# A change to a kernel

A Trainium2 kernel in raw Bass. Each change is traced through the code before it is run; then its result is given, and at the end why.

## The inputs

From the reference program:

~~~python
kernel_name = 'mk_flamingo_gated_d1_seqx_r8_808dc8'
~~~

The reference program's inputs, by name, type and shape:

~~~text
x: float32 [2, 512, 128]
ctx_1024: float32 [2, 32, 128]
g_xattn: float32 [1]
g_ffn: float32 [1]
L0_xattn_Wq: float32 [128, 128]
L0_xattn_bq: float32 [128]
L0_xattn_Wk: float32 [128, 128]
L0_xattn_bk: float32 [128]
L0_xattn_Wv: float32 [128, 128]
L0_xattn_bv: float32 [128]
L0_xattn_Wo: float32 [128, 128]
L0_ffn_Wg: float32 [8, 128]
L0_ffn_W1: float32 [8, 128, 512]
L0_ffn_b1: float32 [8, 512]
L0_ffn_W2: float32 [8, 512, 128]
L0_ffn_b2: float32 [8, 128]
~~~

## The kernel

This version passes the check below. Parts that the changes do not touch are left out, as marked.

~~~python
from contextlib import ExitStack
import concourse.bass as bass
from concourse import mybir
ALU = mybir.AluOpType
ACT = mybir.ActivationFunctionType
AX = mybir.AxisListType
F32 = mybir.dt.float32
F16 = mybir.dt.float16
BF16 = mybir.dt.bfloat16
LN_EPS = 1e-5
K_SCALE = 16.0
P_LOG_SCALE = 5.545177444479562
# ... lines 13 to 16 left out
W_SCALE = 256.0
H_SCALE = 16.0
MASKED = -3.0e38
def gated_block(nc, x, ctx_in, g_xattn, g_ffn, Wq, bq, Wk, bk, Wv, bv, Wo, Wg, W1, b1, W2, b2, out):
    B, N, D = x.shape
    M = ctx_in.shape[1]
    H = 16
    HD = D // H
    E, _, I = W1.shape
    P = 128
    T = N // P
    G = H * M // P
    HG = H // G
    C = I // P
    VC = HG * HD + HG
    BIAS_ROWS = 33
    MAX_ROWS = 32 + H
    GATE_ROWS = 32 + E
    assert (B, N, D, M, E, I) == (2, 512, 128, 32, 8, 512)
    R_WG, R_B1, R_BQ, R_BK = 0, E, E + E * C, E + E * C + 1
    R_ALL = R_BK + 1
    S = B * E
    with ExitStack() as stack:
        def sb(name, shape, dt):
            return stack.enter_context(nc.sbuf_tensor(name, shape, dt))
        def sem(name):
            return stack.enter_context(nc.semaphore(name))
        bank = [stack.enter_context(nc.psum_tensor(f"bank{i}", [P, 512], F32)) for i in range(8)]
        ones = sb("ones", [P, P], F32)
        ident = sb("ident", [P, P], F32)
        ident_b = sb("ident_b", [P, P], BF16)
        ones33 = sb("ones33", [BIAS_ROWS, P], F16)
        head_mask = sb("head_mask", [P, H], F32)
# ... lines 50 to 56 stand in the diff
        wkvo = sb("wkvo", [P, 3, D], F32)
        wq_sb = sb("wq_sb", [P, D], F32)
        smalls = sb("smalls", [R_ALL, D], F32)
        bv_row = sb("bv_row", [1, D], F32)
        g_row = sb("g_row", [1, 2], F32)
        b2_sb = sb("b2_sb", [GATE_ROWS, D], F32)
        wT = sb("wT", [P, 3, D], F32)
        ctxT = sb("ctxT", [P, B * M], F32)
        ctxT4 = sb("ctxT4", [P, B, HG, M], F32)
        smallT = sb("smallT", [P, R_ALL], F32)
        bq33 = sb("bq33", [P, BIAS_ROWS], F32)
        tanh_g = sb("tanh_g", [P, 2], F32)
        half_gate = sb("half_gate", [P, 2], F32)
        b2_hi = sb("b2_hi", [GATE_ROWS, D], F16)
        b2_lo = sb("b2_lo", [GATE_ROWS, D], F16)
        wo32 = sb("wo32", [P, D], F32)
        wo_hi = sb("wo_hi", [P, D], F16)
        wo_lo = sb("wo_lo", [P, D], F16)
        kT = sb("kT", [P, B, M], F32)
        k_bd = sb("k_bd", [P, B, H, M], F32)
        kq_hi = sb("kq_hi", [P, B, H * M], F16)
        kq_lo = sb("kq_lo", [P, B, H * M], F16)
        bias33 = sb("bias33", [BIAS_ROWS, B, H * M], F16)
        bias_col = sb("bias_col", [P, B, G], F32)
        v32 = sb("v32", [P, B, D], F32)
        vr = sb("vr", [P, B, G, VC], F16)
        v_lo = sb("v_lo", [P, B, G, HG * HD], F16)
# ... lines 84 to 89 left out
        x_hi = sb("x_hi", [P, B, N], F16)
        x_lo = sb("x_lo", [P, B, N], F16)
        maxes = sb("maxes", [P, B, T, H], F32)
        max_hl = sb("max_hl", [P, B, T, MAX_ROWS], BF16)
        maxT = sb("maxT", [MAX_ROWS, B, N], BF16)
        p32 = sb("p32", [P, B, G, N], F32)
        p_hi = sb("p_hi", [P, B, G, N], F16)
        p_lo = sb("p_lo", [P, B, G, N], F16)
        r_den = sb("r_den", [P, B, T, G, HG], F32)
        o32 = xln
        o_hi = sb("o_hi", [P, B, N], F16)
        o_lo = sb("o_lo", [P, B, N], F16)
        x1 = sb("x1", [P, B, T, D], F32)
        zln = xln
        zT = k_bd[:, :, :, :].rearrange("p b h m -> p b (h m)")
        z_hi = sb("z_hi", [P, B, N], F16)
        z_lo = sb("z_lo", [P, B, N], F16)
# ... lines 107 to 119 left out
        gates_hl = sb("gates_hl", [P, B, T, GATE_ROWS], F16)
        gatesT = sb("gatesT", [GATE_ROWS, B, N], F16)
        w_scale = sb("w_scale", [P, I], F32)
        unit = sb("unit", [P, I], F32)
        raw1 = sb("raw1", [P, E, I], F32)
        raw2 = sb("raw2", [P, E, C * D], F32)
        w1_hi = sb("w1_hi", [P, E * I], F16)
# ... lines 127 to 133 stand in the diff
        gated = sb("gated", [P, 2, N], F32)
        accT = sb("accT", [P, B, N], F32)
        out_sb = xln
        ld_x = [sem(f"ld_x{b}") for b in range(B)]
# ... lines 138 to 142 left out
        consts, pool_step, w_step = (sem(n) for n in ("consts", "pool_step", "w_step"))
        wkT_ps, wT_ps, smallT_ps, kT_ps, v_ps, g_ps = (
            sem(n) for n in ("wkT_ps", "wT_ps", "smallT_ps", "kT_ps", "v_ps", "g_ps"))
        ident_done, head_mask_done, bq33_zero, wkT_done, ctxT4_done = (
            sem(n) for n in ("ident_done", "head_mask_done", "bq33_zero", "wkT_done", "ctxT4_done"))
        wT_done, ctxT_done, smallT_done, bq33_done, tanh_done = (
            sem(n) for n in ("wT_done", "ctxT_done", "smallT_done", "bq33_done", "tanh_done"))
        kT_done, kbd_done, kq_ps, bias_row_ps, bias_col_ps = (
            sem(n) for n in ("kT_done", "kbd_done", "kq_ps", "bias_row_ps", "bias_col_ps"))
        kq_hi_done, kq_lo_done, bias_row_done, bias_col_done, v_done, wo_done = (
            sem(n) for n in ("kq_hi_done", "kq_lo_done", "bias_row_done", "bias_col_done", "v_done", "wo_done"))
        dve_step = sem("dve_step")
        xln_done, xT_ps, x_hi_done, x_lo_done = (sem(n) for n in ("xln_done", "xT_ps", "x_hi_done", "x_lo_done"))
        var_done, rstd_done = sem("var_done"), sem("rstd_done")
        scores_ps, max_done, max_split, maxT_ps, maxT_done = (
            sem(n) for n in ("scores_ps", "max_done", "max_split", "maxT_ps", "maxT_done"))
# ... lines 159 to 162 left out
        zln_done, zT_ps, zT_done, z_hi_done, z_lo_done = (
            sem(n) for n in ("zln_done", "zT_ps", "zT_done", "z_hi_done", "z_lo_done"))
# ... lines 165 to 167 left out
        b2_done, b2_ps, acc_begun, gate_ps, gate_done = (
            sem(n) for n in ("b2_done", "b2_ps", "acc_begun", "gate_ps", "gate_done"))
        w1_split, w2_split = sem("w1_split"), sem("w2_split")
        up_ps, gelu_done, hi_dve, hi_act, h_split, down_ps, gated_done, acc_done = (
            sem(n) for n in ("up_ps", "gelu_done", "hi_dve", "hi_act", "h_split", "down_ps", "gated_done", "acc_done"))
# ... lines 173 to 176 left out
        w2_dram = W2.rearrange("e (c p) d -> p e c d", p=P)
        wT_bank = bank[3][:, 0:D].rearrange("p (w d) -> p w d", w=1)
        wvoT_bank = bank[5][:, 0:2 * D].rearrange("p (w d) -> p w d", w=2)
        ctxT_bank = bank[1][:, 0:B * M]
# ... lines 181 to 189 stand in the diff
        scoresT_bank = [bank[4], bank[5]]
        maxT_bank = [bank[7], bank[6]]
        pv_bank = [bank[0], bank[1]]
        oT_bank = [bank[6], bank[0]]
        attn_bank = [bank[7], bank[1]]
        zT_bank = [bank[6], bank[0]]
# ... lines 196 to 202 stand in the diff
        block = stack.enter_context(nc.Block())
        def part(start, size):
            return slice(start, start + size) if isinstance(start, int) else bass.ds(start, size)
        @block.sync
        def _(sp):
# ... lines 208 to 212 left out
            for e in range(E):
                sp.dma_start(raw1[:, e, :], W1[e]).then_inc(ld_w[e], 16)
# ... lines 215 to 224 left out
        def _(pool):
            gp = nc.gpsimd
            gp.memset(ones[:, :], 1.0).then_inc(pool_step, 1)
            pool.wait_ge(pool_step, 1)
            gp.affine_select(out=ident[:, :], in_=ones[:, :], pattern=[[-1, P]], compare_op=ALU.is_equal, fill=0.0,
                             base=0, channel_multiplier=1).then_inc(ident_done, 1)
            gp.memset(bq33[:, :], 0.0).then_inc(bq33_zero, 1)
            gp.memset(head_mask[:, :], K_SCALE * HD ** -0.5).then_inc(pool_step, 1)
            gp.memset(neg_half[:, :], -0.5).then_inc(pool_step, 1)
            pool.wait_ge(pool_step, 3)
            gp.affine_select(out=head_mask[:, :], in_=head_mask[:, :], pattern=[[-HD, H]], compare_op=ALU.is_ge,
                             fill=0.0, base=0, channel_multiplier=1).then_inc(pool_step, 1)
            pool.wait_ge(pool_step, 4)
            gp.affine_select(out=head_mask[:, :], in_=head_mask[:, :], pattern=[[HD, H]], compare_op=ALU.is_ge,
                             fill=0.0, base=HD - 1, channel_multiplier=-1).then_inc(head_mask_done, 1)
            def rstd_of(n):
                pool.wait_ge(var_done, n + 1)
                gp.tensor_tensor(rstd[:, n % B, :], var_eps[:, n % B, :], neg_half[:, :],
                                 ALU.pow).then_inc(rstd_done, 1)
# ... lines 244 to 264 stand in the diff
            gp.affine_select(out=ident_b[:, :], in_=ones[:, :], pattern=[[-1, P]], compare_op=ALU.is_equal, fill=0.0,
                             base=0, channel_multiplier=1).then_inc(consts, 1)
            gp.affine_select(out=ident_h[:, :], in_=ones[:, :], pattern=[[-1, P]], compare_op=ALU.is_equal, fill=0.0,
                             base=0, channel_multiplier=1).then_inc(consts, 1)
            gp.memset(gates_hl[:, :, :, :], 0.0).then_inc(consts, 1)
            gp.memset(b2_hi[:, :], 0.0).then_inc(consts, 1)
            gp.memset(b2_lo[:, :], 0.0).then_inc(consts, 1)
            gp.iota(expert_no[:, :, :], [[0, T], [1, E]], base=0, channel_multiplier=0,
                    allow_small_or_imprecise_dtypes=True).then_inc(consts, 1)
            gp.memset(w_scale[:, :], W_SCALE).then_inc(pool_step, 1)
            gp.memset(unit[:, :], 1.0).then_inc(pool_step, 1)
            pool.wait_ge(pool_step, 12)
            def split_weights(e):
                pool.wait_ge(ld_w[e], 32)
                for n, (raw, hi, lo, done) in enumerate(((raw1, w1_hi, w1_lo, w1_split),
# ... lines 280 to 296 stand in the diff
                    s = E + 2 * pair + k
                    pool.wait_ge(acc_done, s)
                    pool.wait_ge(gated_done, s + 1)
                    gp.tensor_tensor(accT[:, 1, :], accT[:, 1, :], gated[:, k, :], ALU.add).then_inc(acc_done, 1)
        @block.scalar
        def _(act):
            ac = nc.scalar
# ... lines 304 to 312 left out
            def high_half(dst, src, ready, value, done):
                act.wait_ge(ready, value)
                ac.copy(dst, src).then_inc(done, 1)
            def x_high(b):
# ... lines 317 to 322 stand in the diff
            def exponentials(b, g):
                act.wait_ge(scoresT_ps, b * G + g + 1)
                ac.activation(p32[:, b, g, :], scoresT_bank[g % 2][:, :], ACT.Exp, bias=bias_col[:, b, g:g + 1],
                              scale=1.0 / K_SCALE).then_inc(exp_done, 1)
            def p_high(b, g):
                act.wait_ge(exp_done, b * G + g + 1)
                ac.copy(p_hi[:, b, g, :], p32[:, b, g, :]).then_inc(p_hi_done, 1)
            def o_high(b):
                high_half(o_hi[:, b, :], oT_bank[b][:, :], oT_ps, b + 1, o_hi_done)
            def z_high(b):
                high_half(z_hi[:, b, :], zT_bank[b][:, :], zT_ps, b + 1, z_hi_done)
                act.wait_ge(z_lo_done, b + 1)
                ac.copy(zT[:, b, :], zT_bank[b][:, :]).then_inc(zT_done, 1)
            def router_tanh(b):
                act.wait_ge(gap_done, b + 1)
                ac.activation(th[:, b, :], gap[:, b, :], ACT.Tanh, scale=0.5).then_inc(th_done, 1)
# ... lines 339 to 351 stand in the diff
                for c in range(C):
                    act.wait_ge(up_ps, C * s + c + 1)
                    act.wait_ge(smallT_done, 1)
                    ac.activation(h32[k][:, c, :], up_bank[c][:, :], ACT.Gelu, bias=smallT[:, part(R_B1 + e * C + c, 1)],
                                  scale=1.0 / W_SCALE).then_inc(gelu_done, 1)
                if not isinstance(s, int) or s >= 2:
                    act.wait_ge(down_ps, s - 1)
                act.wait_ge(gelu_done, C * s + C)
                ac.activation(h_hi[:, k, 2:4, :], h32[k][:, 2:4, :], ACT.Copy, scale=H_SCALE).then_inc(hi_act, 1)
            act.wait_ge(wkT_ps, 1)
            ac.copy(wT[:, 0, :], wT_bank[:, 0, :]).then_inc(wkT_done, 1)
            act.wait_ge(kT_ps, 1)
            act.wait_ge(smallT_done, 1)
            ac.activation(kT[:, :, :], kT_bank.rearrange("p (b m) -> p b m", b=B), ACT.Identity,
                          bias=smallT[:, R_BK:R_BK + 1]).then_inc(kT_done, 1)
            x_high(0)
            kq_high(0)
            act.wait_ge(wT_ps, 1)
# ... lines 370 to 416 stand in the diff
            def product(out_, a_hi, a_lo, b_hi, b_lo, start=True, stop=True):
                te.matmul(out_, a_hi, b_hi, start=start, stop=False, skip_group_check=True)
                te.matmul(out_, a_hi, b_lo, start=False, stop=False, skip_group_check=True)
                return te.matmul(out_, a_lo, b_hi, start=False, stop=stop, skip_group_check=True)
            def transpose_x(b):
                pe.wait_ge(xln_done, b + 1)
                for t in range(T):
                    t_ = te.transpose(xT_bank[b][:, t * P:(t + 1) * P], xln[:, b, t, :], ident[:, :])
                t_.then_inc(xT_ps, 1)
            def keys(b):
                pe.wait_ge(kbd_done, b + 1)
                te.matmul(kq_bank[b][:, :], wq_sb[:, :], k_bd[:, b].rearrange("p h m -> p (h m)"), start=True,
                          stop=True).then_inc(kq_ps, 1)
                te.matmul(bias_row_bank[b][0:BIAS_ROWS, :], bq33[:, :], k_bd[:, b].rearrange("p h m -> p (h m)"),
                          start=True, stop=True).then_inc(bias_row_ps, 1)
            def scores(b, *tiles):
                for t in tiles:
                    if t == 0:
                        pe.wait_ge(x_hi_done, b + 1)
                        pe.wait_ge(x_lo_done, b + 1)
                        pe.wait_ge(kq_hi_done, b + 1)
                        pe.wait_ge(kq_lo_done, b + 1)
                        pe.wait_ge(bias_row_done, b + 1)
                    n = b * T + t
                    if n >= 2:
                        pe.wait_ge(max_done, n - 1)
                    rows = slice(t * P, (t + 1) * P)
                    product(scores_bank[n % 2][:, :], x_hi[:, b, rows], x_lo[:, b, rows], kq_hi[:, b, :],
# ... lines 445 to 450 stand in the diff
                    t_ = te.transpose(maxT_bank[b][0:MAX_ROWS, t * P // 2:(t + 1) * P // 2].bitcast(BF16),
                                      max_hl[:, b, t, :], ident_b[:, :])
                t_.then_inc(maxT_ps, 1)
            def scores_transposed(b, *groups):
                for g in groups:
                    n = b * G + g
                    if g == 0:
                        pe.wait_ge(maxT_done, b + 1)
                    if n >= 2:
                        pe.wait_ge(exp_done, n - 1)
                    rows = slice(g * P, (g + 1) * P)
                    product(scoresT_bank[n % 2][:, :], kq_hi[:, b, rows], kq_lo[:, b, rows], x_hi[:, b, :],
                            x_lo[:, b, :], stop=False)
                    te.matmul(scoresT_bank[n % 2][:, :], neg_sel[:, g].rearrange("p h m -> p (h m)"), maxT[:, b, :],
                              start=False, stop=True, skip_group_check=True).then_inc(scoresT_ps, 1)
            def values(b):
                pe.wait_ge(p_hi_done, (b + 1) * G)
                pe.wait_ge(p_lo_done, (b + 1) * G)
                for half in range(2):
                    for u in range(2):
                        t = 2 * half + u
                        rows = slice(t * P, (t + 1) * P)
                        for g in range(G):
                            at = (u * G + g) * VC
                            first = u == 0 and g == 0
                            last = u == 1 and g == G - 1
                            full = pv_bank[half][:, at:at + VC]
                            te.matmul(full, p_hi[:, b, g, rows], vr[:, b, g, :], start=first, stop=False,
                                      skip_group_check=True)
                            te.matmul(full[:, 0:HG * HD], p_hi[:, b, g, rows], v_lo[:, b, g, :], start=False,
                                      stop=False, skip_group_check=True)
                            t_ = te.matmul(full, p_lo[:, b, g, rows], vr[:, b, g, :], start=False, stop=last,
                                           skip_group_check=True)
                    t_.then_inc(pv_ps, 1)
            def transpose_o(b):
                for t in range(T):
                    if t % 2 == 0:
                        pe.wait_ge(o_done, 2 * b + t // 2 + 1)
                    t_ = te.transpose(oT_bank[b][:, t * P:(t + 1) * P], o32[:, b, t, :], ident[:, :])
                t_.then_inc(oT_ps, 1)
            def attention_out(b):
                pe.wait_ge(o_hi_done, b + 1)
                pe.wait_ge(o_lo_done, b + 1)
                for t in range(T):
                    rows = slice(t * P, (t + 1) * P)
                    t_ = product(attn_bank[b][:, rows], o_hi[:, b, rows], o_lo[:, b, rows], wo_hi[:, :], wo_lo[:, :],
                                 start=(t == 0), stop=(t == T - 1))
                t_.then_inc(attn_ps, 1)
            def transpose_z(b):
                pe.wait_ge(zln_done, b + 1)
                for t in range(T):
                    t_ = te.transpose(zT_bank[b][:, t * P:(t + 1) * P], zln[:, b, t, :], ident[:, :])
                t_.then_inc(zT_ps, 1)
            def router(b):
                pe.wait_ge(zT_done, b + 1)
                for t in range(T):
                    t_ = te.matmul(logits_bank[b][:, t * E:(t + 1) * E], zT[:, b, t * P:(t + 1) * P],
                                   smallT[:, R_WG:R_WG + E], start=True, stop=True)
                t_.then_inc(logits_ps, 1)
            def transpose_gates(b):
                pe.wait_ge(gates_done, b + 1)
                pe.wait_ge(z_lo_done, b + 1)
                for t in range(T):
# ... lines 514 to 530 stand in the diff
                        pe.wait_ge(gelu_done, C * s - C + c + 1)
                    cols = part(e * I + c * P, P)
                    product(up_bank[c][:, :], w1_hi[:, cols], w1_lo[:, cols], z_hi[:, b, :],
                            z_lo[:, b, :]).then_inc(up_ps, 1)
            def down(s, e, k):
                if not isinstance(s, int) or s >= 2:
                    pe.wait_ge(gated_done, s - 1)
                for c in range(C):
                    if c % 2 == 0:
                        pe.wait_ge(h_split, 2 * s + c // 2 + 1)
                    cols = part(e * C * D + c * D, D)
                    t_ = product(down_bank[k][:, :], w2_hi[:, cols], w2_lo[:, cols], h_hi[:, k, c, :], h_lo[:, k, c, :],
                                 start=(c == 0), stop=(c == C - 1))
                t_.then_inc(down_ps, 1)
            def up0(e):
                pe.wait_ge(w1_split, e + 1)
                up(e, 0, e)
            def down0(e):
                pe.wait_ge(w2_split, e + 1)
# ... lines 550 to 556 stand in the diff
            pe.wait_ge(ident_done, 1)
            pe.wait_ge(ld_wk, 16)
            te.transpose(wT_bank[:, 0, :], wkvo[:, 0, :], ident[:, :]).then_inc(wkT_ps, 1)
            pe.wait_ge(ld_ctx, 16)
            te.transpose(ctxT_bank, ctx_sb[:, :], ident[0:B * M, 0:B * M])
            pe.wait_ge(ld_small, 64)
            te.transpose(smallT_bank, smalls[:, :], ident[0:R_ALL, 0:R_ALL]).then_inc(smallT_ps, 1)
            pe.wait_ge(wkT_done, 1)
            pe.wait_ge(ctxT_done, 1)
            te.matmul(kT_bank, wT[:, 0, :], ctxT[:, :], start=True, stop=True).then_inc(kT_ps, 1)
# ... lines 567 to 569 left out
            keys(0)
            pe.wait_ge(ld_wvo, 32)
            for w in range(1, 3):
                t_ = te.transpose(wvoT_bank[:, w - 1, :], wkvo[:, w, :], ident[:, :])
            t_.then_inc(wT_ps, 1)
            pe.wait_ge(ld_rows, 48)
            pe.wait_ge(wT_done, 1)
            te.matmul(g_bank, ones[0:1, :], g_row[:, :], start=True, stop=True).then_inc(g_ps, 1)
# ... lines 578 to 605 stand in the diff
            scores(1, 2)
            transpose_o(0)
# ... lines 608 to 663 stand in the diff
        def _(dve):
            ve = nc.vector
            count = [0]
# ... lines 667 to 678 left out
            def normalise(dst, src, b, value, done):
                dve.wait_ge(rstd_done, value)
                for t in range(T):
                    i_ = ve.tensor_scalar(dst[:, b, t, :], src[:, b, t, :], moments[:, b, t, 0:1],
                                          rstd[:, b, t:t + 1], ALU.subtract, ALU.mult)
                i_.then_inc(done, 1)
            def apart(b):
                ve.tensor_tensor(k_bd[:, b], kT[:, b, :].unsqueeze(1).to_broadcast([P, H, M]),
                                 head_mask[:, :].unsqueeze(2).to_broadcast([P, H, M]), ALU.mult).then_inc(kbd_done, 1)
# ... lines 688 to 690 left out
            def x_low(b):
                low_half(x_lo[:, b, :], xT_bank[b][:, :], x_hi[:, b, :], x_hi_done, b + 1).then_inc(x_lo_done, 1)
            def keys_low(b):
                low_half(kq_lo[:, b, :], kq_bank[b][:, :], kq_hi[:, b, :], kq_hi_done, b + 1).then_inc(kq_lo_done, 1)
                dve.wait_ge(bias_row_ps, b + 1)
                link(ve.tensor_copy(bias33[:, b, :], bias_row_bank[b][0:BIAS_ROWS, :]))
                ve.tensor_tensor(bias33[32:33, b, :], bias_row_bank[b][32:33, :], bias33[32:33, b, :],
                                 ALU.subtract).then_inc(bias_row_done, 1)
            def maxima(b, *tiles):
                for t in tiles:
                    n = b * T + t
                    dve.wait_ge(scores_ps, n + 1)
                    ve.tensor_reduce(maxes[:, b, t, :], scores_bank[n % 2][:, :].rearrange("p (h m) -> p h m", h=H),
                                     AX.X, ALU.max).then_inc(max_done, 1)
            def split_maxima(b):
                dve.wait_ge(max_done, T * (b + 1))
# ... lines 707 to 709 left out
            def values():
                dve.wait_ge(v_ps, 1)
                for b in range(B):
                    link(ve.tensor_tensor(
                        v32[:, b, :].rearrange("p (g h d) -> p (g h) d", g=G, h=HG),
                        v_bank[:, b, :].rearrange("p (g h d) -> p (g h) d", g=G, h=HG),
                        group_mask[:, :, :].rearrange("p g h -> p (g h)").unsqueeze(2).to_broadcast([P, H, HD]),
                        ALU.mult))
                    v_ = v32[:, b, :].rearrange("p (g c) -> p g c", g=G)
                    ve.tensor_scalar(vr[:, b, :, HG * HD:VC], group_mask[:, :, :], 1.0 / O_SCALE, None, ALU.mult)
                    link(ve.tensor_copy(vr[:, b, :, 0:HG * HD], v_))
                    i_ = ve.tensor_tensor(v_lo[:, b, :, :], v_, vr[:, b, :, 0:HG * HD], ALU.subtract)
                i_.then_inc(v_done, 1)
            def output_weights():
                dve.wait_ge(tanh_done, 1)
                dve.wait_ge(wT_done, 1)
# ... lines 726 to 741 left out
            def p_low(b, g):
                dve.wait_ge(p_hi_done, b * G + g + 1)
                ve.tensor_tensor(p_lo[:, b, g, :], p32[:, b, g, :], p_hi[:, b, g, :],
                                 ALU.subtract).then_inc(p_lo_done, 1)
            def normalise_heads(b, half):
# ... lines 747 to 750 left out
                ve.tensor_tensor(
                    o32[:, b, 2 * half:2 * half + 2, :].rearrange("p t (g h d) -> p (t g) h d", g=G, h=HG),
                    sums[:, :, 0:HG * HD].rearrange("p u (h d) -> p u h d", h=HG),
                    r_.unsqueeze(3).to_broadcast([P, 2 * G, HG, HD]), ALU.mult).then_inc(o_done, 1)
            def o_low(b):
                low_half(o_lo[:, b, :], oT_bank[b][:, :], o_hi[:, b, :], o_hi_done, b + 1).then_inc(o_lo_done, 1)
            def residual(b):
                dve.wait_ge(attn_ps, b + 1)
                link(ve.scalar_tensor_tensor(
                    out=x1[:, b].rearrange("p t d -> p (t d)"), in0=attn_bank[b][:, :],
                    scalar=1.0 / (O_SCALE * WO_SCALE), in1=x_sb[:, b].rearrange("p t d -> p (t d)"), op0=ALU.mult,
                    op1=ALU.add))
                moments_of(x1, b)
            def z_low(b):
                low_half(z_lo[:, b, :], zT_bank[b][:, :], z_hi[:, b, :], z_hi_done, b + 1).then_inc(z_lo_done, 1)
            def wide(ap):
                return ap.unsqueeze(2).to_broadcast([P, T, E])
            def first_of(b, values_, top, pick):
                link(ve.tensor_reduce(top[:, b, :], values_, AX.X, ALU.max))
                link(ve.tensor_tensor(r_a[:, b], values_, wide(top[:, b, :]), ALU.is_equal))
                link(ve.scalar_tensor_tensor(out=r_b[:, b], in0=r_a[:, b], scalar=-float(E), in1=expert_no[:, :, :],
                                             op0=ALU.mult, op1=ALU.add))
                link(ve.tensor_reduce(least[:, b, :], r_b[:, b], AX.X, ALU.min))
                link(ve.tensor_tensor(pick[:, b], r_b[:, b], wide(least[:, b, :]), ALU.is_equal))
            def choose(b):
# ... lines 776 to 780 left out
                link(ve.scalar_tensor_tensor(out=logits[:, b], in0=pick1[:, b], scalar=MASKED, in1=logits[:, b],
                                             op0=ALU.mult, op1=ALU.add))
                first_of(b, logits[:, b], top2, pick2)
                ve.tensor_tensor(gap[:, b, :], top1[:, b, :], top2[:, b, :], ALU.subtract).then_inc(gap_done, 1)
            def weigh(b):
                dve.wait_ge(th_done, b + 1)
                ve.tensor_scalar(w_1[:, b, :], th[:, b, :], 1.0, half_gate[:, 0:1], ALU.add, ALU.mult)
                link(ve.tensor_scalar(w_2[:, b, :], th[:, b, :], -1.0, half_gate[:, 1:2], ALU.add, ALU.mult))
                ve.tensor_tensor(pick1[:, b], pick1[:, b], wide(w_1[:, b, :]), ALU.mult)
                link(ve.tensor_tensor(pick2[:, b], pick2[:, b], wide(w_2[:, b, :]), ALU.mult))
# ... lines 791 to 794 left out
            def split_hidden(s, k):
                if not isinstance(s, int) or s >= 2:
                    dve.wait_ge(down_ps, s - 1)
                for j in range(2):
                    chunks = slice(2 * j, 2 * j + 2)
                    if j == 0:
                        dve.wait_ge(gelu_done, C * s + 2)
                        ve.tensor_scalar(h_hi[:, k, chunks, :], h32[k][:, chunks, :], H_SCALE, None,
                                         ALU.mult).then_inc(hi_dve, 1)
                        dve.wait_ge(hi_dve, s + 1)
                    else:
                        dve.wait_ge(hi_act, s + 1)
                    ve.scalar_tensor_tensor(out=h_lo[:, k, chunks, :], in0=h32[k][:, chunks, :], scalar=H_SCALE,
# ... lines 808 to 820 stand in the diff
                dve.wait_ge(acc_begun, 1)
                if e >= 1:
                    dve.wait_ge(acc_done, e)
                dve.wait_ge(gated_done, e + 1)
                ve.tensor_tensor(accT[:, 0, :], accT[:, 0, :], gated[:, e % 2, :], ALU.add).then_inc(acc_done, 1)
# ... lines 826 to 837 left out
            ve.tensor_copy(bq33[:, 0:1], smallT[:, R_BQ:R_BQ + 1])
            ve.tensor_copy(bq33[:, 32:33], smallT[:, R_BQ:R_BQ + 1]).then_inc(bq33_done, 1)
# ... lines 840 to 842 left out
            for b in range(B):
                for h in range(HG):
                    i_ = ve.tensor_copy(ctxT4[:, b, h, :], ctxT_bank[:, b * M:(b + 1) * M])
            i_.then_inc(ctxT4_done, 1)
            x_low(0)
            dve.wait_ge(ld_x[1], 16)
            moments_of(x_sb, 1)
            keys_low(0)
            apart(1)
# ... lines 852 to 862 stand in the diff
            normalise_heads(0, 1)
            output_weights()
            maxima(1, 2)
            o_low(0)
            maxima(1, 3)
            split_maxima(1)
            residual(0)
# ... lines 870 to 901 stand in the diff
            with dve.Fori(0, E // 2 - 1) as pair:
                for k in range(2):
                    s, e = E + 2 * pair + k, 2 * pair + k
                    split_hidden(s + 1, 1 - k)
                    gate(s, 1, e, k)
            split_hidden(S - 1, 1)
            gate(S - 2, 1, E - 2, 0)
            finish(0)
            gate(S - 1, 1, E - 1, 1)
# ... lines 911 to 927 left out
~~~

## The check

Each version is built for the chip and then run in the instruction-level simulator with its race detector on. The run must end, and the outputs must be finite and agree with the reference within bounds. A version can fail by a data race, a semaphore race, a deadlock, NaN or inf, wrong values, a read of memory that it has not written, or a refusal by the build. The simulator fills memory that was never written with NaN and refuses most reads of bytes that still belong to an earlier tile.

## Change 1, to the kernel above

~~~diff
--- before.py
+++ after.py
@@ -50,7 +50,7 @@
         group_mask = sb("group_mask", [P, G, HG], F32)
         neg_sel = sb("neg_sel", [MAX_ROWS, G, HG, M], BF16)
         expert_no = sb("expert_no", [P, T, E], F32)
-        pick_expert = sb("pick_expert", [GATE_ROWS, E, P], F16)
+        pick_expert = sb("pick_expert", [GATE_ROWS, E * P], F16)
         ident_h = sb("ident_h", [P, P], F16)
         x_sb = sb("x_sb", [P, B, T, D], F32)
         ctx_sb = sb("ctx_sb", [B * M, D], F32)
@@ -127,7 +127,8 @@
         w1_lo = sb("w1_lo", [P, E * I], F16)
         w2_hi = sb("w2_hi", [P, E * C * D], F16)
         w2_lo = sb("w2_lo", [P, E * C * D], F16)
-        gate_all = [sb("gate_all", [P, E, N], F32), raw1]
+        gate_all = sb("gate_all", [P, E, N], F32)
+        gate_now = gate_all
         h32 = [p32[:, 0], sb("h32", [P, C, N], F32)]
         h_hi = sb("h_hi", [P, 2, C, N], F16)
         h_lo = sb("h_lo", [P, 2, C, N], F16)
@@ -181,9 +182,9 @@
         smallT_bank = bank[1][:, B * M:B * M + R_ALL]
         kT_bank = bank[2][:, 0:B * M]
         g_bank = bank[5][:, 256:258]
-        bias_col_bank = bank[7][:, 0:B * G]
+        bias_col_bank = [bank[5], bank[6]]
         v_bank = bank[0][:, 0:B * D].rearrange("p (b d) -> p b d", b=B)
-        kq_bank = [bank[4], bank[5]]
+        kq_bank = [bank[4], bank[3]]
         bias_row_bank = [bank[6], bank[6]]
         xT_bank = [bank[0], bank[1]]
         scores_bank = [bank[2], bank[3]]
@@ -196,7 +197,7 @@
         logits_bank = [bank[0], bank[1]]
         gatesT_bank = [bank[1], bank[0]]
         b2_bank = [bank[0], bank[1]]
-        gate_bank = [[bank[1], bank[0]], [bank[0], bank[1]]]
+        gate_bank = [bank[1], bank[0]]
         up_bank = [bank[4], bank[5], bank[6], bank[7]]
         down_bank = [bank[2], bank[3]]
         out_bank = [bank[0], bank[1]]
@@ -244,21 +245,21 @@
             rstd_of(0)
             gp.memset(group_mask[:, :, :], 1.0).then_inc(pool_step, 1)
             gp.memset(neg_sel[:, :, :, :], 0.0).then_inc(pool_step, 1)
-            gp.memset(pick_expert[:, :, :], 0.0).then_inc(pool_step, 1)
+            gp.memset(pick_expert[:, :], 0.0).then_inc(pool_step, 1)
             gp.memset(ones33[:, :], 1.0).then_inc(consts, 1)
             pool.wait_ge(pool_step, 7)
             gp.affine_select(out=group_mask[:, :, :], in_=group_mask[:, :, :], pattern=[[0, G], [-M, HG]],
                              compare_op=ALU.is_ge, fill=0.0, base=0, channel_multiplier=1).then_inc(pool_step, 1)
             gp.affine_select(out=neg_sel[:, :, :, :], in_=neg_sel[:, :, :, :], pattern=[[-HG, G], [-1, HG], [0, M]],
                              compare_op=ALU.not_equal, fill=-1.0, base=0, channel_multiplier=1).then_inc(pool_step, 1)
-            gp.affine_select(out=pick_expert[:, :, :], in_=pick_expert[:, :, :], pattern=[[-1, E], [0, P]],
+            gp.affine_select(out=pick_expert[:, :], in_=pick_expert[:, :], pattern=[[-1, E], [0, P]],
                              compare_op=ALU.not_equal, fill=1.0, base=0, channel_multiplier=1).then_inc(pool_step, 1)
             pool.wait_ge(pool_step, 10)
             gp.affine_select(out=group_mask[:, :, :], in_=group_mask[:, :, :], pattern=[[0, G], [M, HG]],
                              compare_op=ALU.is_ge, fill=0.0, base=M - 1, channel_multiplier=-1).then_inc(consts, 1)
             gp.affine_select(out=neg_sel[:, :, :, :], in_=neg_sel[:, :, :, :], pattern=[[-HG, G], [-1, HG], [0, M]],
                              compare_op=ALU.not_equal, fill=-1.0, base=-32, channel_multiplier=1).then_inc(consts, 1)
-            gp.affine_select(out=pick_expert[:, :, :], in_=pick_expert[:, :, :], pattern=[[-1, E], [0, P]],
+            gp.affine_select(out=pick_expert[:, :], in_=pick_expert[:, :], pattern=[[-1, E], [0, P]],
                              compare_op=ALU.not_equal, fill=1.0, base=-32, channel_multiplier=1).then_inc(consts, 1)
             gp.memset(max_hl[:, :, :, :], 0.0).then_inc(consts, 1)
             rstd_of(1)
@@ -280,17 +281,16 @@
                                                          (raw2, w2_hi, w2_lo, w2_split))):
                     gp.tensor_tensor(raw[:, e, :], raw[:, e, :], w_scale[:, :], ALU.mult).then_inc(w_step, 1)
                     pool.wait_ge(w_step, 4 * e + 2 * n + 1)
-                    gp.tensor_copy(hi[:, e * I:(e + 1) * I], raw[:, e, :]).then_inc(w_step, 1)
+                    gp.tensor_tensor(hi[:, e * I:(e + 1) * I], raw[:, e, :], unit[:, :], ALU.mult).then_inc(w_step, 1)
                     pool.wait_ge(w_step, 4 * e + 2 * n + 2)
                     gp.tensor_tensor(lo[:, e * I:(e + 1) * I], raw[:, e, :], hi[:, e * I:(e + 1) * I],
                                      ALU.subtract).then_inc(done, 1)
-            for e in range(4):
+            for e in range(3):
                 split_weights(e)
             rstd_of(2)
-            for e in range(4, 7):
+            for e in range(3, E):
                 split_weights(e)
             rstd_of(3)
-            split_weights(7)
             pool.wait_ge(acc_begun, B)
             with pool.Fori(0, E // 2) as pair:
                 for k in range(2):
@@ -317,6 +317,10 @@
                 high_half(x_hi[:, b, :], xT_bank[b][:, :], xT_ps, b + 1, x_hi_done)
             def kq_high(b):
                 high_half(kq_hi[:, b, :], kq_bank[b][:, :], kq_ps, b + 1, kq_hi_done)
+            def bias_columns(b):
+                act.wait_ge(bias_col_ps, b + 1)
+                ac.activation(bias_col[:, b, :], bias_col_bank[b][:, 0:G], ACT.Copy, bias=P_LOG_SCALE,
+                              scale=1.0 / K_SCALE).then_inc(bias_col_done, 1)
             def max_rows(b):
                 act.wait_ge(maxT_ps, b + 1)
                 ac.copy(maxT[:, b, :], maxT_bank[b][0:MAX_ROWS, 0:N // 2].bitcast(BF16)).then_inc(maxT_done, 1)
@@ -339,13 +343,18 @@
             def gate_rows(b):
                 act.wait_ge(gatesT_ps, b + 1)
                 ac.copy(gatesT[:, b, :], gatesT_bank[b][0:GATE_ROWS, 0:N // 2].bitcast(F16)).then_inc(gatesT_done, 1)
+            def begin_acc(b):
                 act.wait_ge(b2_ps, b + 1)
                 ac.activation(accT[:, b, :], b2_bank[b][:, :], ACT.Copy,
                               scale=1.0 / (GATE_SCALE * B2_SCALE)).then_inc(acc_begun, 1)
-            def spread_gates(b, *experts):
+            def keep_gates(*experts):
                 for e in experts:
-                    act.wait_ge(gate_ps, b * E + e + 1)
-                    ac.copy(gate_all[b][:, e, :], gate_bank[b][e % 2][:, :]).then_inc(gate_done, 1)
+                    act.wait_ge(gate_ps, e + 1)
+                    ac.copy(gate_all[:, e, :], gate_bank[e % 2][:, :]).then_inc(gate_done, 1)
+            def keep_gates1(s, k):
+                act.wait_ge(gated_done, s - 1)
+                act.wait_ge(gate_ps, s + 1)
+                ac.copy(gate_now[:, k, :], gate_bank[0][:, :]).then_inc(gate_done, 1)
             def gelus(s, e, k):
                 if not isinstance(s, int) or s >= 2:
                     act.wait_ge(h_split, 2 * s - 2)
@@ -370,47 +379,47 @@
             ac.copy(wT[:, 1:3, :], wvoT_bank).then_inc(wT_done, 1)
             act.wait_ge(g_ps, 1)
             ac.activation(tanh_g[:, :], g_bank, ACT.Tanh).then_inc(tanh_done, 1)
-            act.wait_ge(bias_col_ps, 1)
-            ac.activation(bias_col[:, :, :], bias_col_bank.rearrange("p (b g) -> p b g", b=B), ACT.Copy,
-                          bias=P_LOG_SCALE, scale=1.0 / K_SCALE).then_inc(bias_col_done, 1)
             x_high(1)
-            kq_high(1)
+            bias_columns(0)
             max_rows(0)
             act.wait_ge(bias_col_done, 1)
             for g in range(G):
                 exponentials(0, g)
                 p_high(0, g)
+                if g == 1:
+                    kq_high(1)
             o_high(0)
+            bias_columns(1)
             max_rows(1)
+            act.wait_ge(bias_col_done, 2)
             for g in range(G):
                 exponentials(1, g)
             z_high(0)
             gelus(0, 0, 0)
             router_tanh(0)
             gelus(1, 1, 1)
+            gelus(2, 2, 0)
             gate_rows(0)
-            spread_gates(0, 0, 1)
+            begin_acc(0)
+            keep_gates(0, 1)
             for g in range(G):
                 p_high(1, g)
-            spread_gates(0, 2, 3)
-            gelus(2, 2, 0)
-            spread_gates(0, 4, 5, 6, 7)
+            keep_gates(2, 3)
             gelus(3, 3, 1)
+            keep_gates(4, 5, 6, 7)
+            gelus(4, 4, 0)
             o_high(1)
-            gelus(4, 4, 0)
+            gelus(5, 5, 1)
+            gelus(6, 6, 0)
             z_high(1)
-            gelus(5, 5, 1)
             router_tanh(1)
+            gelus(7, 7, 1)
             gate_rows(1)
-            act.wait_ge(w1_split, E)
-            spread_gates(1, 0, 1)
-            gelus(6, 6, 0)
-            spread_gates(1, 2, 3)
-            gelus(7, 7, 1)
-            spread_gates(1, 4, 5, 6, 7)
+            begin_acc(1)
             with act.Fori(0, E // 2) as pair:
                 for k in range(2):
                     gelus(E + 2 * pair + k, 2 * pair + k, k)
+                    keep_gates1(E + 2 * pair + k, k)
         @block.tensor
         def _(pe):
             te = nc.tensor
@@ -445,6 +454,12 @@
                             kq_lo[:, b, :], stop=False)
                     te.matmul(scores_bank[n % 2][:, :], ones33[:, :], bias33[:, b, :], start=False, stop=True,
                               skip_group_check=True).then_inc(scores_ps, 1)
+            def bias_columns(b):
+                pe.wait_ge(bias_row_done, b + 1)
+                for g in range(G):
+                    t_ = te.matmul(bias_col_bank[b][:, g:g + 1], bias33[:, b, g * P:(g + 1) * P], ones33[:, 0:1],
+                                   start=True, stop=True)
+                t_.then_inc(bias_col_ps, 1)
             def transpose_max(b):
                 pe.wait_ge(max_split, b + 1)
                 for t in range(T):
@@ -514,17 +529,22 @@
                     t_ = te.transpose(gatesT_bank[b][0:GATE_ROWS, t * P // 2:(t + 1) * P // 2].bitcast(F16),
                                       gates_hl[:, b, t, :], ident_h[:, :])
                 t_.then_inc(gatesT_ps, 1)
+            def b2_sum(b):
                 pe.wait_ge(gatesT_done, b + 1)
                 te.matmul(b2_bank[b][:, :], b2_hi[:, :], gatesT[:, b, :], start=True, stop=False)
                 te.matmul(b2_bank[b][:, :], b2_lo[:, :], gatesT[:, b, :], start=False, stop=True).then_inc(b2_ps, 1)
-            def spread_gates(b, *experts):
+            def spread_gates0(*experts):
                 for e in experts:
                     if e == 1:
-                        pe.wait_ge(acc_begun, b + 1)
+                        pe.wait_ge(acc_begun, 1)
                     elif e > 1:
-                        pe.wait_ge(gate_done, b * E + e - 1)
-                    te.matmul(gate_bank[b][e % 2][:, :], pick_expert[:, e, :], gatesT[:, b, :], start=True,
+                        pe.wait_ge(gate_done, e - 1)
+                    te.matmul(gate_bank[e % 2][:, :], pick_expert[:, e * P:(e + 1) * P], gatesT[:, 0, :], start=True,
                               stop=True).then_inc(gate_ps, 1)
+            def spread_gates1(s, e):
+                pe.wait_ge(gate_done, s)
+                te.matmul(gate_bank[0][:, :], pick_expert[:, part(e * P, P)], gatesT[:, 1, :], start=True,
+                          stop=True).then_inc(gate_ps, 1)
             def up(s, b, e):
                 for c in range(C):
                     if not isinstance(s, int) or s >= 1:
@@ -550,7 +570,6 @@
                 down(e, e, e % 2)
             def transpose_out(b):
                 pe.wait_ge(acc_done, (b + 1) * E)
-                pe.wait_ge(gate_done, B * E)
                 for t in range(T):
                     t_ = te.transpose(out_bank[b][:, t * P:(t + 1) * P], accT[:, b, t * P:(t + 1) * P], ident[:, :])
                 t_.then_inc(out_ps, 1)
@@ -578,28 +597,20 @@
             pe.wait_ge(consts, 11)
             pe.wait_ge(kT_done, 1)
             scores(0, 0, 1, 2, 3)
-            pe.wait_ge(tanh_done, 1)
-            pe.wait_ge(kbd_done, 2)
-            for b in range(B):
-                for g in range(G):
-                    t_ = te.matmul(bias_col_bank[:, b * G + g:b * G + g + 1],
-                                   k_bd[:, b, g * HG:(g + 1) * HG].rearrange("p h m -> p (h m)"), bq33[:, 0:1],
-                                   start=True, stop=True)
-            t_.then_inc(bias_col_ps, 1)
-            transpose_x(1)
-            pe.wait_ge(bias_row_done, 1)
-            pe.wait_ge(wT_done, 1)
-            keys(1)
-            pe.wait_ge(bias_col_done, 1)
-            transpose_max(0)
-            pe.wait_ge(x_lo_done, 1)
+            pe.wait_ge(ctxT4_done, 1)
             for b in range(B):
                 te.matmul(v_bank[:, b, :], ctxT4[:, b].rearrange("p h m -> p (h m)"), wT[:, 1, :], start=True,
                           stop=False)
                 t_ = te.matmul(v_bank[:, b, :], ones[0:1, :], bv_row[:, :], start=False, stop=True)
             t_.then_inc(v_ps, 1)
-            pe.wait_ge(kq_lo_done, 2)
-            scores_transposed(0, 0, 1, 2, 3)
+            transpose_x(1)
+            pe.wait_ge(tanh_done, 1)
+            bias_columns(0)
+            transpose_max(0)
+            scores_transposed(0, 0, 1)
+            pe.wait_ge(max_done, T)
+            keys(1)
+            scores_transposed(0, 2, 3)
             scores(1, 0, 1)
             pe.wait_ge(v_done, 1)
             values(0)
@@ -608,56 +619,60 @@
             scores(1, 3)
             pe.wait_ge(wo_done, 1)
             attention_out(0)
+            bias_columns(1)
+            pe.wait_ge(bias_col_done, 2)
             transpose_max(1)
             scores_transposed(1, 0, 1, 2, 3)
             transpose_z(0)
-            router(0)
             pe.wait_ge(z_hi_done, 1)
             pe.wait_ge(z_lo_done, 1)
             pe.wait_ge(exp_done, B * G)
             up0(0)
+            router(0)
             up0(1)
+            down0(0)
+            up0(2)
             transpose_gates(0)
-            spread_gates(0, 0, 1)
-            down0(0)
-            spread_gates(0, 2, 3)
-            up0(2)
-            spread_gates(0, 4, 5)
             down0(1)
-            spread_gates(0, 6, 7)
+            b2_sum(0)
+            spread_gates0(0, 1)
             up0(3)
+            spread_gates0(2, 3)
+            down0(2)
+            spread_gates0(4, 5)
+            up0(4)
+            spread_gates0(6, 7)
             pe.wait_ge(gate_done, E)
             values(1)
-            down0(2)
+            down0(3)
             transpose_o(1)
-            up0(4)
+            up0(5)
             attention_out(1)
-            down0(3)
+            down0(4)
+            up0(6)
             transpose_z(1)
+            down0(5)
             router(1)
-            up0(5)
-            down0(4)
+            up0(7)
             transpose_gates(1)
-            spread_gates(1, 0, 1)
-            up0(6)
-            down0(5)
-            spread_gates(1, 2, 3)
-            up0(7)
-            spread_gates(1, 4, 5)
             down0(6)
-            spread_gates(1, 6, 7)
+            b2_sum(1)
             pe.wait_ge(z_hi_done, 2)
             pe.wait_ge(z_lo_done, 2)
             up(E, 1, 0)
             down0(7)
+            pe.wait_ge(acc_begun, B)
             with pe.Fori(0, E // 2 - 1) as pair:
                 for k in range(2):
                     s, e = E + 2 * pair + k, 2 * pair + k
                     up(s + 1, 1, e + 1)
+                    spread_gates1(s, e)
                     down(s, e, k)
             up(S - 1, 1, E - 1)
+            spread_gates1(S - 2, E - 2)
             down(S - 2, E - 2, 0)
             transpose_out(0)
+            spread_gates1(S - 1, E - 1)
             down(S - 1, E - 1, 1)
             transpose_out(1)
         @block.vector
@@ -808,13 +823,13 @@
                                             in1=h_hi[:, k, chunks, :], op0=ALU.mult,
                                             op1=ALU.subtract).then_inc(h_split, 1)
             def gate(s, b, e, k):
-                dve.wait_ge(gate_done, b * E + E if b else s + 1)
+                dve.wait_ge(gate_done, s + 1)
                 if not isinstance(s, int) or s >= 2:
                     dve.wait_ge(acc_done, s - 1)
                 dve.wait_ge(down_ps, s + 1)
                 ve.scalar_tensor_tensor(
                     out=gated[:, k, :], in0=down_bank[k][:, :], scalar=1.0 / (H_SCALE * W_SCALE * GATE_SCALE),
-                    in1=gate_all[b][:, part(e, 1), :].rearrange("p e n -> p (e n)"), op0=ALU.mult,
+                    in1=gate_now[:, k, :] if b else gate_all[:, e, :], op0=ALU.mult,
                     op1=ALU.mult).then_inc(gated_done, 1)
             def accumulate0(e):
                 gate(e, 0, e, e % 2)
@@ -852,11 +867,12 @@
             normalise(xln, x_sb, 1, 2, xln_done)
             maxima(0, 0, 1, 2, 3)
             split_maxima(0)
+            values()
             x_low(1)
-            keys_low(1)
-            values()
             for g in range(G):
                 p_low(0, g)
+                if g == 1:
+                    keys_low(1)
             maxima(1, 0)
             normalise_heads(0, 0)
             maxima(1, 1)
@@ -870,32 +886,32 @@
             normalise(zln, x1, 0, B + 1, zln_done)
             router_constants()
             z_low(0)
+            split_hidden(0, 0)
             choose(0)
-            split_hidden(0, 0)
+            split_hidden(1, 1)
             weigh(0)
-            split_hidden(1, 1)
+            split_hidden(2, 0)
             accumulate0(0)
             for g in range(G):
                 p_low(1, g)
-            split_hidden(2, 0)
             accumulate0(1)
             split_hidden(3, 1)
+            accumulate0(2)
+            split_hidden(4, 0)
             normalise_heads(1, 0)
             normalise_heads(1, 1)
-            accumulate0(2)
+            accumulate0(3)
             o_low(1)
-            split_hidden(4, 0)
+            split_hidden(5, 1)
             residual(1)
-            accumulate0(3)
+            accumulate0(4)
             normalise(zln, x1, 1, B + 2, zln_done)
+            split_hidden(6, 0)
             z_low(1)
+            accumulate0(5)
             choose(1)
-            split_hidden(5, 1)
-            accumulate0(4)
+            split_hidden(7, 1)
             weigh(1)
-            split_hidden(6, 0)
-            accumulate0(5)
-            split_hidden(7, 1)
             accumulate0(6)
             split_hidden(E, 0)
             accumulate0(7)
~~~

### Trace

1. The diff, hunk by hunk.
 - `pick_expert` becomes `[GATE_ROWS, E * P]`, with its memset, two `affine_select` calls and slices.
 - `gate_all` becomes one buffer and `gate_now` aliases it. `raw1` is no longer reused for gates.
 - `bias_col_bank` becomes banks 5 and 6, `kq_bank[1]` becomes bank 3, and `gate_bank` is `[bank1, bank0]`.
 - Pool: the high half comes from a multiply by `unit`; the splits are grouped 3 and 5.
 - ACT: `bias_columns(b)`, `begin_acc`, `keep_gates` and `keep_gates1`, with a new order.
 - PE: `bias_columns(b)` from `bias33`, `b2_sum`, `spread_gates0` and `spread_gates1`. `v` moves earlier, `keys(1)` moves between the transposed scores, and `router(0)` moves behind `up0(0)`.
 - `transpose_out` drops its `gate_done` wait.
 - DVE: `gate` waits `s + 1`, and the order of calls changes.

2. `pick_expert`. The pattern `[[-1, E], [0, P]]` covers 8·128 = 1024 elements, the new free size. Column block e is 1.0 at rows e and 32+e, as before, and `e * P:(e + 1) * P` selects it. The operand is 2-D fp16 in SBUF on Pool, so no PSUM rule is touched.

3. Bias columns. Is `bias33` a right source? Row 0 holds the fp16 bias and row 32 the remainder. Rows 1 to 31 come from zero columns of `bq33`. Contracting 33 rows with `ones33[:, 0:1]` gives hi+lo, with fp16 on both sides. Row 32 is finished at `bias_row_done`, which `pe.wait_ge(bias_row_done, b + 1)` awaits. The values stay close to the fp32 product.

4. Bank 5 for b=0. Earlier holders are wvoT and g: PE waited `wT_done` before g, and `pe.wait_ge(tanh_done, 1)` precedes the columns. The next writer is transposed group 1, behind `maxT_done` 1. ACT issues `max_rows(0)` after the column read, and the Trainium skill gives ScalarE a strict FIFO. Bank 6 for b=1 held oT0, whose reads `attention_out(0)` awaited through `o_hi_done` and `o_lo_done`; `pe.wait_ge(bias_col_done, 2)` guards the next writer.

5. `kq_bank[1]` = bank 3, last read by maxima n=3. `pe.wait_ge(max_done, T)` is 4, so that read is over. Scores n=5 writes bank 3 again, after scores n=4 waited `kq_hi_done` 2 and `kq_lo_done` 2. Can it hang? ACT reaches `kq_high(1)` after exp g=1. PE needs only those two groups before `keys(1)`, and DVE's `keys_low(1)` sits after `p_low(0, 1)`. The cycle is open.

6. `v` moves up to bank 0. xT0's readers are covered by `x_hi_done` and `x_lo_done` in `scores(0, 0)`. `wT_done` was awaited, and `ctxT4_done` now is. `values(0)` overwrites bank 0 after `v_done`.

7. `router(0)` move. Removing it from before `up0(0)` also moves its first line, `pe.wait_ge(zT_done, 1)`. Who needed that wait? `zT_bank[0]` is bank 6, and `up_bank[2]` is bank 6.
 - ACT in `z_high(0)` copies z_hi, then `act.wait_ge(z_lo_done, b + 1)`, then `ac.copy(zT[:, b, :], zT_bank[b][:, :])`, which reads all of bank 6 and increments `zT_done`.
 - PE now runs `transpose_z(0)`, waits `z_hi_done` 1, `z_lo_done` 1 and `exp_done` 8, then `w1_split` 1, then `up(0, 0, 0)`.
 - In `up` at s=0 the guard `s >= 1` is false, so there is no wait for c=0..3. c=0 writes bank 4, c=1 bank 5 and c=2 bank 6 with `start=True`.

8. Does any other line order the zT copy before c=2? `z_lo_done` 1 releases both the copy and PE, so it orders neither against the other. `z_hi_done` belongs to the earlier copy. `exp_done` 8 comes from ACT work before `z_high(0)`. `w1_split` is Pool work with no link to `zT_done`. The only printed consumer is `router`, now issued after all four chunks of `up0(0)`. Six matmuls on banks 4 and 5 precede c=2; that is a delay, not an ordering. Both accesses cover 128 partitions of one bank, which the Trainium skill lists as a PSUM collision between TensorE and ScalarE, needing a semaphore guard by bank. The full text of `up0` and `up` is printed, so no hidden line stands between. The question is left open by the code: a PE write and an ACT read of bank 6 run unordered.

9. Second batch. zT1 sits in bank 0, outside the up banks. `router(1)` waits `zT_done` 2 before `transpose_gates(1)` writes bank 0, so this side is ordered.

10. Gates of batch 0. Gate 0 goes to bank 1 after `gatesT_done`, and gate 1 to bank 0 after `acc_begun` 1. e=2 waits `gate_done` 1 and e=7 waits `gate_done` 6. `values(1)` waits `gate_done` 8.

11. Gates of batch 1. s=8: PE waits `gate_done` 8 and `acc_begun` 2. ACT waits `gated_done` 7, so slot 0 is free. s=9 waits `gated_done` 8, and s=15 waits 14, after the last reader of slot 1 at s=13. DVE waits `gate_done` s+1 before reading. `transpose_out(0)` uses bank 0, whose last gate e=7 was finished. `transpose_out(1)` follows `acc_done` 16, hence all gates.

12. Progress. PE `down0(2)` needs `gated_done` 1, DVE `accumulate0(0)` needs `gate_done` 1, and ACT `keep_gates(0, 1)` follows `gelus(2)`, whose `up0(2)` and `down0(0)` are earlier on PE. At s=8 ACT does the gelu before the gate copy, and PE does `up(9)` then the spread, so each has its producer. No cycle appears.

13. Pool's multiply by `unit` writes the same fp16 rounding; `unit` is memset before `pool.wait_ge(pool_step, 12)`.

14. Weighing. Space, values and progress close. The one surviving fault is the unordered pair on bank 6: ACT's zT copy against up chunk c=2 of step 0. A detector that goes by semaphore order would report it whatever the timing. It might escape only if overlap in time were needed, since the copy probably ends within the first six matmuls. The forecast is a data race.

Verdict before the run: it fails with a data race (chance of passing: 12 in 100).

### Result

The version failed with a data race.

~~~text
PsumBankConflict: PSUM bank conflict (core 0): PE WRITE(bank6) and the earlier Activation READ(bank6) both use PSUM bank 6, partitions 0-31, and nothing orders them: the earlier instruction is Activation instruction #36 and engine PE is only synchronized with Activation instructions through #35.
Prior Instruction I-307 : ACT TensorCopy wait:S[z_lo_done]>=1 out=[dt.float32@k_bd_set:[[1024, 128], [1, 512]]] in=[dt.float32@bank6_set:[[512, 128], [1, 512]]]  update:S[zT_done]++1
Current Instruction I-852 :  PE Matmult out=[dt.float32@bank6_set:[[512, 128], [1, 512]]] in=[dt.float16@z_hi_set:[[1024, 128], [1, 512]], dt.float16@w1_hi_set+256:[[4096, 128], [1, 128]]] start_tensor_calc=True stop_tensor_calc=False tile_size=(128, 128) tile_position=(0, 0) 
~~~

## Trying a fix

Steps 7 and 8 found it: I-307 is ACT's `zT` copy, Activation #36, reading bank 6; I-852 is PE's c=2 matmul of `up0(0)`; PE is synchronized only through #35. A repair can supply `zT_done` 1 before `up0(0)`, without moving `router(0)` back.

~~~diff
--- before.py
+++ after.py
@@ -628,4 +628,5 @@
             pe.wait_ge(z_lo_done, 1)
             pe.wait_ge(exp_done, B * G)
+            pe.wait_ge(zT_done, 1)
             up0(0)
             router(0)
~~~

The wait puts ACT's copy before every chunk of `up0(0)`. It cannot close a cycle: the copy needs only `transpose_z(0)`, already issued, and DVE's `z_low(0)`, which precedes `split_hidden(0, 0)`. Batch 1 is covered by the wait in `router(1)`. No buffer or count changes. The remaining risk is a later fault in the reordered gates, or a value error, that the stop at I-852 hid; the printed waits show neither, so a pass is likely. Chance of passing: 87 in 100.

The patched version passed the check.

The run confirms that ordering ACT's copy before `up0(0)` removes the conflict and that no second fault that this check sees hid behind it; the patched version was not run on a chip. It cures the fault. Chunks c=0 and c=1, on banks 4 and 5, can no longer overlap the copy; a wait before c=2 would suffice. "The copy needs only" omits ACT's earlier `exponentials(1, g)`, which `exp_done` 8 already covers.

## Why change 1 failed

A semaphore that releases both the last reader and the next writer of a bank orders neither against the other; `z_lo_done` 1 does just that. Before the change, `router(0)` stood ahead of `up0(0)`, and its first line protected the bank.

A chip is exposed too. The Trainium skill's PSUM page says a TensorE write and a ScalarE read in one bank and quadrant at the same time are not arbitrated, raise an error and can return wrong data. Whether they overlap in time here is not run.

The trace in hindsight. The forecast of a data race was right, and by the real cause. Steps 7 and 8 decided it and hold: the wait that moved with `router(0)`, then the search for another line ordering the copy before c=2. The count in step 8 holds: three matmuls per `product` times two chunks gives six. The remark in step 14 that the copy probably ends within them is a guess that no run shows. The patched version adds one wait and keeps the rest of the change, so its pass settles for the checker the doubts closed in steps 2 to 6 and 9 to 13. The trace named no second fault, and none showed.

To carry over. When a call on one engine is moved later, list the waits inside it and check whether the instructions it used to precede relied on them, for instance to free a PSUM bank or another buffer; a semaphore that releases both the last reader and the next writer does not by itself order the two.
